# A change to a kernel

A Trainium2 kernel in Tile. Each change is traced through the code before it is run; then its result is given, and at the end why.

## The inputs

From the reference program:

~~~python
kernel_name = 'mk_prb_d2_jaxref_r4_6b225a'
~~~

The reference program's inputs, by name, type and shape:

~~~text
L0_attn_x: float32 [2, 2048, 256]
L0_attn_c_attn_w: float32 [256, 768]
L0_attn_c_attn_b: float32 [768]
L0_attn_c_proj_w: float32 [256, 256]
L0_attn_c_proj_b: float32 [256]
L0_ffn_ln_g: float32 [256]
L0_ffn_ln_b: float32 [256]
L0_ffn_abel_w: float32 [256, 256]
L0_ffn_abel_b: float32 [256]
L0_ffn_gate_w_moe: float32 [256, 8]
L0_ffn_gate_b_moe: float32 [8]
L0_ffn_w1: float32 [8, 256, 1024]
L0_ffn_b1: float32 [8, 1024]
L0_ffn_w2: float32 [8, 1024, 256]
L0_ffn_b2: float32 [8, 256]
L0_ffn_gens: float32 [3, 256, 256]
L0_ffn_mix_w: float32 [512, 1]
L0_ffn_mix_b: float32 [1]
L1_attn_in_proj_w: float32 [1024, 256]
L1_attn_conv_w: float32 [512, 1, 4]
L1_attn_conv_b: float32 [512]
L1_attn_x_proj_w: float32 [48, 512]
L1_attn_dt_proj_w: float32 [512, 16]
L1_attn_dt_proj_b: float32 [512]
L1_attn_A_log: float32 [512, 16]
L1_attn_D: float32 [512]
L1_attn_out_proj_w: float32 [256, 512]
L1_ffn_weight: float32 [256, 256]
L1_ffn_alpha: float32 [1]
L1_ffn_bias: float32 [256]
~~~

## The kernel

This version passes the check below. Parts that the changes do not touch are left out, as marked.

~~~python
from contextlib import ExitStack
import numpy as np
import concourse.bass as bass
import concourse.tile as tile
from concourse import mybir
from concourse.masks import make_identity
from concourse._compat import with_exitstack
F32 = mybir.dt.float32
AF = mybir.ActivationFunctionType
ALU = mybir.AluOpType
AX = mybir.AxisListType
PSUM = bass.MemoryType.PSUM
DRAM = bass.MemoryType.DRAM
P = 128
B = 2
S = 2048
D = 256
NT = B * S // P
TPB = S // P
CH = 512
H = 16
HS = 16
NG = 4
E = 8
# ... lines 25 to 30 left out
DI = 512
NB = DI // P
DS = 16
DC = 4
DR = 16
# ... lines 36 to 39 left out
SQUARINGS = 18
# ... lines 41 to 43 left out
def _place(table, sizes):
    at = 0
# ... lines 46 to 80 left out
def tile_model(ctx: ExitStack, tc: tile.TileContext, t, out):
    nc = tc.nc
    const = ctx.enter_context(tc.tile_pool(name="const", bufs=1))
# ... lines 84 to 87 left out
    def col(name):
        a, z = _COLS[name]
        return cols[:, a:z]
    def row(name):
        a, z = _ROWS[name]
        return rows[:, a:z]
    ident = const.tile([P, P], F32, name="ident")
# ... lines 95 to 97 left out
    xa = const.tile([P, NT, D], F32, name="xa")
# ... lines 99 to 105 left out
    def stats_of(pool, src, n, name):
        st = pool.tile([P, n, 6], F32, tag="st", name=f"st_{name}")
        mv = pool.tile([P, n, 2], F32, tag="mv", name=f"mv_{name}")
# ... lines 109 to 120 left out
    out_tiles = out.rearrange("(n p) d -> p n d", p=P)
    QT = CH // P
    NCH = NT // QT
    with ExitStack() as c0:
# ... lines 125 to 131 left out
        with tc.tile_pool(name="x1", bufs=1) as x1p:
            xn1T = x1p.tile([P, 2, B * S], F32, name="xn1T")
            with tc.tile_pool(name="pa", bufs=2) as pa, tc.tile_pool(
                name="pa_w", bufs=1
            ) as pa_w, tc.tile_pool(name="pa_ps", bufs=4, space=PSUM) as pa_ps, tc.tile_pool(
                name="pa_pg", bufs=1, space=PSUM
            ) as pa_pg, tc.tile_pool(name="pa_pa", bufs=3, space=PSUM) as pa_pa:
                for c in range(NCH):
                    xg = xa[:, c * QT : (c + 1) * QT, :]
# ... lines 141 to 148 left out
                for c in range(NCH):
                    xg = xa[:, c * QT : (c + 1) * QT, :]
                    mv = stats_of(pa, xg, QT, f"a{c}")
# ... lines 152 to 158 left out
                    for k in range(2):
# ... lines 160 to 167 left out
                        nc.scalar.activation(
# ... lines 169 to 171 left out
                            scale=col("ln_g")[:, k : k + 1],
                            bias=col("ln_b")[:, k : k + 1],
# ... lines 174 to 205 left out
                    nc.gpsimd.tensor_tensor(
                        xg, xg, row("b_proj").unsqueeze(1).to_broadcast([P, QT, D]), ALU.add
# ... lines 208 to 213 left out
                nc.vector.tensor_tensor(
                    lg, logits, row("gate_b").unsqueeze(1).to_broadcast([P, NT, E]), ALU.add
                )
            routes = route(tc, row, ones, lg, n2_d, x_d, keep, stage)
            attention(tc, t, col, row, ident, ones, xn1T, xa, rot)
        experts(tc, t, col, row, ident, xa, rot, ab_d, x_d, y_d, routes)
    state_space(tc, t, col, row, ident, ones, xa, out_tiles, stats_of, rstd_of)
def exponentials(tc, t, row, ident, ones, pool, ps_pool, rot):
# ... lines 222 to 224 left out
    for k in range(2):
        nc.gpsimd.tensor_copy(eye[:, k, k * P : (k + 1) * P], ident)
    def product(lt, r, name):
        ps = ps_pool.tile([P, 2, D], F32, tag="misc", name=name)
        for m in range(2):
            for k in range(2):
                nc.tensor.matmul(
                    ps[:, m, :],
                    lhsT=lt[:, k, m * P : (m + 1) * P],
                    rhs=r[:, k, :],
                    start=(k == 0),
                    stop=(k == 1),
                )
        return ps
    def transposed(r, tag, bufs, name):
        ps = ps_pool.tile([P, 2, D], F32, tag="misc", name=f"{name}_ps")
        for m in range(2):
            for k in range(2):
                nc.tensor.transpose(
                    ps[:, k, m * P : (m + 1) * P], r[:, m, k * P : (k + 1) * P], ident
                )
        rt = pool.tile([P, 2, D], F32, tag=tag, bufs=bufs, name=name)
        nc.scalar.copy(rt, ps)
        return rt
    left = None
    for g in range(3):
        a = pool.tile([P, 2, D], F32, tag="ga", bufs=1, name=f"ga{g}")
        nc.sync.dma_start(a, t["gens"][g])
        at = pool.tile([P, 2, D], F32, tag="gat", bufs=1, name=f"gat{g}")
        nc.sync.dma_start(at, t["gens_t"][g])
        ab = pool.tile([P, 2, D], F32, tag="r", bufs=2, name=f"ab{g}")
        nc.scalar.activation(ab, a, AF.Abs)
        ps = ps_pool.tile([P, 2, D], F32, tag="misc", name=f"nrm{g}")
# ... lines 258 to 261 left out
        yield
        on = pool.tile([P, SQUARINGS], F32, tag="on", bufs=1, name=f"on{g}")
        nc.vector.tensor_scalar(on, row("thr"), norm, None, ALU.is_lt)
# ... lines 265 to 268 left out
        scale = down[:, SQUARINGS - 1 : SQUARINGS]
# ... lines 270 to 276 left out
        yield
        nc.vector.tensor_scalar(at, at, scale, None, ALU.mult)
        nc.vector.tensor_scalar(a, a, scale, 1.0 / TERMS, ALU.mult, ALU.mult)
        r = pool.tile([P, 2, D], F32, tag="r", bufs=2, name=f"r{g}")
        nc.vector.tensor_tensor(r, a, eye, ALU.add)
        yield
        for k in range(TERMS - 1, 0, -1):
            ps = product(at, r, f"h{g}_{k}")
            r = pool.tile([P, 2, D], F32, tag="r", bufs=2, name=f"r{g}_{k}")
            nc.vector.scalar_tensor_tensor(r, ps, 1.0 / k, eye, ALU.mult, ALU.add)
            yield
        rt = transposed(r, "rt", 1, f"rt{g}")
        yield
        for i in range(SQUARINGS):
            j = SQUARINGS - 1 - i
            ps = product(rt, r, f"q{g}_{i}")
            keep = pool.tile([P, 2, D], F32, tag="ga", bufs=1, name=f"keep{g}_{i}")
            nc.scalar.activation(keep, r, AF.Copy, scale=off[:, j : j + 1])
            r = pool.tile([P, 2, D], F32, tag="r", bufs=2, name=f"r{g}_q{i}")
            nc.vector.scalar_tensor_tensor(r, ps, on[:, j : j + 1], keep, ALU.mult, ALU.add)
            yield
            if i < SQUARINGS - 1:
                rt = transposed(r, "rt", 1, f"rt{g}_{i}")
                yield
        if g == 0:
            left = transposed(r, "left", 1, "left0")
        elif g == 1:
            ps = product(r, left, "left1_ps")
            left = pool.tile([P, 2, D], F32, tag="left", bufs=1, name="left1")
            nc.scalar.copy(left, ps)
        else:
            ps = product(left, r, "rot_ps")
            nc.scalar.copy(rot, ps)
        yield
def attention(tc, t, col, row, ident, ones, xn1T, xa, rot):
    nc = tc.nc
    NJ = S // CH
    QT = CH // P
    HC = CH // 2
    BF = mybir.dt.bfloat16
    with ExitStack() as ctx:
        w = ctx.enter_context(tc.tile_pool(name="at_w", bufs=1))
        qk = ctx.enter_context(tc.tile_pool(name="at_qk", bufs=3))
        vp = ctx.enter_context(tc.tile_pool(name="at_v", bufs=2))
        pp = ctx.enter_context(tc.tile_pool(name="at_p", bufs=3))
        sm = ctx.enter_context(tc.tile_pool(name="at_s", bufs=2))
        ex = ctx.enter_context(tc.tile_pool(name="at_e", bufs=1))
        ps_s = ctx.enter_context(tc.tile_pool(name="at_ps", bufs=3, space=PSUM))
        ps_v = ctx.enter_context(tc.tile_pool(name="at_pv", bufs=1, space=PSUM))
        ps_m = ctx.enter_context(tc.tile_pool(name="at_pm", bufs=1, space=PSUM))
        wq = w.tile([P, 2, NG, P], F32, name="wq")
        nc.sync.dma_start(wq, t["wq"])
        wk = w.tile([P, 2, NG, P], F32, name="wk")
        nc.sync.dma_start(wk, t["wk"])
# ... lines 331 to 340 left out
        nc.gpsimd.tensor_copy(identb, ident)
        masks = []
        for step, name in ((1, "mask_qk"), (-1, "mask_kq")):
# ... lines 344 to 354 left out
            masks.append(mask)
# ... lines 356 to 358 left out
        for i in range(2):
            pl = w.tile([P, QT, NG, 32], F32, name=f"place{i}")
            nc.gpsimd.memset(pl, 0.0)
            places.append(pl)
        def project(b, g):
            u = f"{b}_{g}"
            qT = qk.tile([P, S], F32, tag="qT", name=f"qT_{u}")
            kT = qk.tile([P, S], F32, tag="kT", name=f"kT_{u}")
            made = {"qT": qT, "kT": kT}
            def steps():
                for c in range(NJ // 2):
                    for dst, wt, bias in ((qT, wq, "bq"), (kT, wk, "bk")):
                        ps = ps_s.tile([P, 2, CH], F32, tag="sc", name=f"{bias}_{u}_{c}")
                        for h in range(2):
                            at = b * S + (2 * c + h) * CH
                            for k in range(2):
                                nc.tensor.matmul(
                                    ps[:, h, :],
                                    lhsT=wt[:, k, g, :],
                                    rhs=xn1T[:, k, at : at + CH],
                                    start=(k == 0),
                                    stop=(k == 1),
                                )
                        nc.scalar.activation(
                            dst[:, 2 * c * CH : (2 * c + 2) * CH],
                            ps.rearrange("p h c -> p (h c)"),
                            AF.Identity,
                            bias=col(bias)[:, g : g + 1],
                        )
                        yield
            return made, steps()
        def project_v(b, g, made):
            u = f"{b}_{g}"
            v = made["v"] = vp.tile([P, TPB, NG, 32], F32, tag="v", name=f"v_{u}")
# ... lines 393 to 395 left out
            for i in range(TPB):
                at = b * S + i * P
                for k in range(2):
                    nc.tensor.matmul(
                        ps[:, i],
                        lhsT=xn1T[:, k, at : at + P],
# ... lines 402 to 405 left out
            bv = row("bv")[:, g * GW : (g + 1) * GW].rearrange("p (j i) -> p j i", i=HS)
            for j in range(NG):
                nc.vector.tensor_tensor(
                    v[:, :, j, 0:HS],
                    ps[:, :, j * HS : (j + 1) * HS],
                    bv[:, j : j + 1, :].to_broadcast([P, TPB, HS]),
                    ALU.add,
                )
        def maxima(b, g, made):
            qT, kT = made["qT"], made["kT"]
            for j in range(NJ):
                u = f"{b}_{g}_{j}"
                best = sm.tile([P, QT, NG, NJ], F32, tag="best", name=f"best_{u}")
                for i in range(QT):
                    qs = slice(j * CH + i * P, j * CH + (i + 1) * P)
                    for c in range(j + 1):
                        n = CH if c < j else (i + 1) * P
                        for pr in range(2):
                            ps = ps_s.tile([P, 2, CH], F32, tag="sc", name=f"m_{u}_{i}_{c}_{pr}")
# ... lines 425 to 445 left out
                            if (i, c, pr) == (QT - 1, j, 1):
# ... lines 447 to 450 left out
                                pt = ps_m.tile([P, CH], F32, tag="misc", name=f"mt_{u}")
                                for q in range(QT):
                                    nc.tensor.transpose(
                                        pt[:, q * P : (q + 1) * P],
                                        pl[:, q].rearrange("p j i -> p (j i)"),
                                        ident,
                                    )
                                js = slice(j * CH, (j + 1) * CH)
                                nc.vector.tensor_tensor(qT[:, js], qT[:, js], pt, ALU.add)
                            yield
        def attend(b, g, made, attn):
            qT, kT, v = made["qT"], made["kT"], made["v"]
# ... lines 463 to 476 left out
            def finish(j, pv):
                u = f"{b}_{g}_{j}"
                raw = sm.tile([P, 2, HC], F32, tag="raw", bufs=1, name=f"raw_{u}")
                nc.scalar.copy(raw, pv)
                tr = ps_m.tile([P, 2, 2, 2, 2, 32], F32, tag="misc", name=f"tr_{u}")
                for pr in range(2):
                    for k in range(2):
                        nc.tensor.transpose(
                            tr[:, pr, k].rearrange("p h f i -> p (h f i)"),
                            raw[:, pr, k * P : (k + 1) * P],
                            ident,
# ... lines 488 to 490 left out
                for pr in range(2):
                    for f in range(2):
                        n0 = 2 * f
                        c0 = (g * NG + 2 * pr) * HS
                        nc.vector.tensor_tensor(
                            attn[j][:, n0 : n0 + 2, c0 : c0 + 2 * HS].rearrange("p k (h i) -> p k h i", i=HS),
                            tr[:, pr, :, :, f, 0:HS],
                            inv[:, pr, :, :, f].unsqueeze(3).to_broadcast([P, 2, 2, HS]),
# ... lines 499 to 501 left out
            for j in range(NJ):
                if g == 0:
                    attn[j] = vp.tile([P, QT, D], F32, tag="attn", bufs=4, name=f"attn_{b}_{j}")
                pv = ps_v.tile([P, 2, HC], F32, tag="pv", name=f"pv_{b}_{g}_{j}")
                nc.tensor.matmul(
                    pv.rearrange("p a (b c) -> p (a b) c", c=P),
                    lhsT=zeros,
                    rhs=zeros.unsqueeze(1).to_broadcast([P, QT, P]),
# ... lines 510 to 512 left out
                for kb in range(QT * (j + 1)):
                    off = max(0, kb - QT * j) * P
                    for pr in (1, 0):
                        ps = ps_s.tile([P, 2, CH], F32, tag="sc", name=f"s_{b}_{g}_{j}_{kb}_{pr}")
                        pt = pp.tile([P, 2, CH], F32, tag="pt", name=f"p_{b}_{g}_{j}_{kb}_{pr}")
# ... lines 518 to 535 left out
                        nc.scalar.activation(
                            pt[:, :, off:CH], ps[:, :, off:CH], AF.Exp, scale=float(HS) ** -0.5
# ... lines 538 to 541 left out
                        yield
# ... lines 543 to 545 left out
                if g == NG - 1:
                    done.append(output(b, j, attn[j]))
        def output(b, j, attn):
            aT = sm.tile([P, 2, CH], F32, tag="aT", bufs=1, name=f"aT_{b}_{j}")
            for k in range(2):
                ps = ps_m.tile([P, CH], F32, tag="misc", name=f"aTp_{b}_{j}_{k}")
                for i in range(QT):
                    nc.tensor.transpose(
                        ps[:, i * P : (i + 1) * P], attn[:, i, k * P : (k + 1) * P], ident
                    )
                nc.scalar.copy(aT[:, k, :], ps)
                yield
            for c in range(2):
                po = ps_m.tile([P, 2, D], F32, tag="misc", name=f"po_{b}_{j}_{c}")
                for i in range(2):
                    at = (2 * c + i) * P
                    for k in range(2):
                        nc.tensor.matmul(
                            po[:, i, :],
                            lhsT=aT[:, k, at : at + P],
# ... lines 566 to 569 left out
                n0 = b * TPB + j * QT + 2 * c
                nc.vector.tensor_tensor(xa[:, n0 : n0 + 2, :], xa[:, n0 : n0 + 2, :], po, ALU.add)
                yield
        groups = [(b, g) for b in range(B) for g in range(NG)]
        rotate = exponentials(tc, t, row, ident, ones, ex, ps_m, rot)
        n_units = 2 * QT * NJ * (NJ + 1) // 2
        rot_every = len(groups) * n_units // (3 * (5 + TERMS - 1 + 2 * SQUARINGS))
        made, attn, done = {}, {}, []
        made[0], steps = project(*groups[0])
        for _ in steps:
            pass
        tick = 0
        for s in range(len(groups) + 1):
            ahead, first, second = iter(()), iter(()), iter(())
            if s + 1 < len(groups):
                made[s + 1], ahead = project(*groups[s + 1])
            if s < len(groups):
                first = maxima(*groups[s], made[s])
            if s > 0:
                second = attend(*groups[s - 1], made[s - 1], attn)
            if s < len(groups):
                project_v(*groups[s], made[s])
            for i in range(n_units):
                next(first, None)
                next(second, None)
                if i % (n_units // 6) == n_units // 12:
                    next(ahead, None)
                tick += 1
                if tick % rot_every == 0:
                    next(rotate, None)
                elif done and tick % rot_every == 1 and next(done[0], done) is done:
                    done.pop(0)
            for x in (first, second, ahead):
                for _ in x:
                    pass
        for x in (*done, rotate):
            for _ in x:
                pass
def route(tc, row, ones, lg, n2_d, x_d, keep, stage):
    nc = tc.nc
    full = [P, NT, E]
    wts = keep.tile([P, TOP, NT], F32, name="wts")
    slots = keep.tile([P, TOP, NT], mybir.dt.int32, name="slots")
    wrow = keep.tile([P, MT], mybir.dt.int32, name="wrow")
    who = keep.tile([P, MT], F32, name="who")
    with tc.tile_pool(name="rt", bufs=1) as gp, tc.tile_pool(name="rt_ps", bufs=1, space=PSUM) as pp:
        iota = row("iota").unsqueeze(1).to_broadcast(full)
        late = gp.tile([P, E], F32, name="late")
        nc.vector.tensor_scalar(late, row("iota"), float(E), None, ALU.add)
        late = late.unsqueeze(1).to_broadcast(full)
        tmp = gp.tile(full, F32, name="tmp")
        best, picks = [], []
        for i in range(TOP):
            m = gp.tile([P, NT], F32, name=f"best{i}")
            nc.vector.tensor_reduce(m, lg, AX.X, ALU.max)
            nc.vector.tensor_tensor(tmp, lg, m.unsqueeze(2).to_broadcast(full), ALU.is_equal)
            nc.vector.tensor_scalar(tmp, tmp, -float(E), None, ALU.mult)
            nc.vector.tensor_tensor(tmp, tmp, late, ALU.add)
            at = gp.tile([P, NT], F32, name=f"at{i}")
            nc.vector.tensor_reduce(at, tmp, AX.X, ALU.min)
            pick = gp.tile(full, F32, name=f"pick{i}")
            nc.vector.tensor_tensor(pick, iota, at.unsqueeze(2).to_broadcast(full), ALU.is_equal)
            best.append(m)
            picks.append(pick)
# ... lines 634 to 636 left out
        both = gp.tile(full, F32, name="both")
# ... lines 638 to 649 left out
        rank = pp.tile(full, F32, name="rank")
# ... lines 651 to 657 left out
        tot = pp.tile(full, F32, name="tot")
# ... lines 659 to 673 left out
        for i in range(KT // E):
            nc.vector.tensor_scalar(
                steps[:, i * E : (i + 1) * E], row("iota"), float(SL), float(i * E * SL), ALU.mult, ALU.add
            )
        over = gp.tile([P, E, KT], F32, name="over")
        nc.vector.tensor_tensor(
            over,
            upto[:, :, NT - 1 : NT].to_broadcast([P, E, KT]),
            steps.unsqueeze(1).to_broadcast([P, E, KT]),
            ALU.is_gt,
        )
        tiles = gp.tile([P, E], F32, name="tiles")
# ... lines 686 to 689 left out
        nc.vector.tensor_tensor(base, ends, tiles, ALU.subtract)
        nc.vector.tensor_scalar(base, base, float(SL), None, ALU.mult)
        place = gp.tile(full, F32, name="place")
        nc.vector.tensor_tensor(place, upto.rearrange("p e n -> p n e"), tot, ALU.subtract)
        nc.vector.tensor_tensor(place, place, rank, ALU.add)
        nc.vector.tensor_tensor(place, place, base.unsqueeze(1).to_broadcast(full), ALU.add)
        for i in range(TOP):
            nc.vector.tensor_tensor(tmp, place, picks[i], ALU.mult)
            at = gp.tile([P, NT], F32, name=f"slot{i}")
            nc.vector.tensor_reduce(at, tmp, AX.X, ALU.add)
            nc.vector.tensor_copy(slots[:, i, :], at)
# ... lines 701 to 703 left out
        nc.vector.tensor_tensor(
            past,
            ends[:, 0 : E - 1].unsqueeze(1).to_broadcast([P, MT, E - 1]),
            num.unsqueeze(2).to_broadcast([P, MT, E - 1]),
# ... lines 708 to 716 left out
        nc.vector.tensor_tensor(w2nd, best[1], best[0], ALU.subtract)
        nc.scalar.activation(w2nd, w2nd, AF.Exp)
# ... lines 719 to 721 left out
        for i in range(TOP):
            nc.vector.tensor_tensor(
                picks[i], picks[i], wts[:, i, :].unsqueeze(2).to_broadcast(full), ALU.mult
# ... lines 725 to 727 left out
    for n0 in range(0, NT, W):
        rows = stage.tile([P, W, D], F32, tag="rows", name=f"rows_{n0}")
        nc.sync.dma_start(rows, n2_d[:, n0 : n0 + W, :])
        for w in range(W):
            for i in range(TOP):
                nc.gpsimd.indirect_dma_start(
                    out=x_d[:, :],
                    out_offset=bass.IndirectOffsetOnAxis(
                        ap=slots[:, i, n0 + w : n0 + w + 1], axis=0
# ... lines 737 to 741 left out
def experts(tc, t, col, row, ident, xa, rot, ab_d, x_d, y_d, routes):
    nc = tc.nc
    wd, wts, slots, wrow, who = routes
    with ExitStack() as ctx:
        mp = ctx.enter_context(tc.tile_pool(name="mo", bufs=1))
# ... lines 747 to 750 left out
        nc.vector.tensor_tensor(
            hot,
            who.unsqueeze(2).to_broadcast([P, MT, E]),
            row("iota").unsqueeze(1).to_broadcast([P, MT, E]),
            ALU.is_equal,
        )
        b1 = col("b1").rearrange("p (e f) -> p f e", f=NF)
        part = mp.tile([P, MT, E], F32, name="part")
        for f in range(NF):
            nc.vector.tensor_tensor(
                part, hot, b1[:, f : f + 1, :].to_broadcast([P, MT, E]), ALU.mult
            )
            nc.vector.tensor_reduce(b1s[:, :, f], part, AX.X, ALU.add)
        with ExitStack() as c1:
            wp = c1.enter_context(tc.tile_pool(name="mo_w", bufs=3))
            hp = c1.enter_context(tc.tile_pool(name="mo_h", bufs=2))
            ps_x = c1.enter_context(tc.tile_pool(name="mo_px", bufs=2, space=PSUM))
            ps_h = c1.enter_context(tc.tile_pool(name="mo_ph", bufs=4, space=PSUM))
            ps_o = c1.enter_context(tc.tile_pool(name="mo_po", bufs=2, space=PSUM))
            w1v = t["w1"].rearrange("e p k f -> (e p) (k f)")
            w2v = t["w2"].rearrange("e p f d -> (e p) (f d)")
            for i in range(MT):
# ... lines 773 to 781 left out
                xg = hp.tile([P, 2, D], F32, tag="xg", name=f"xg_{i}")
                nc.sync.dma_start(
                    xg, x_d[i * SL : (i + 1) * SL, :].rearrange("(h p) d -> p h d", p=P)
                )
                px = ps_x.tile([P, 2, SL], F32, tag="x", name=f"px_{i}")
                for k in range(2):
                    for h in range(2):
                        nc.tensor.transpose(
                            px[:, k, h * P : (h + 1) * P], xg[:, h, k * P : (k + 1) * P], ident
                        )
                xT = hp.tile([P, 2, SL], F32, tag="xT", name=f"xT_{i}")
                for k in range(2):
                    nc.vector.tensor_scalar(
                        xT[:, k, :],
                        px[:, k, :],
                        col("ln_g")[:, k : k + 1],
                        col("ln_b")[:, k : k + 1],
# ... lines 799 to 802 left out
                for f in range(NF):
                    ph = ps_h.tile([P, SL], F32, tag="h", name=f"h_{i}_{f}")
# ... lines 805 to 812 left out
                    nc.scalar.activation(hT[:, f, :], ph, AF.Gelu, bias=b1s[:, i, f : f + 1])
# ... lines 814 to 828 left out
        with ExitStack() as c2:
            gp = c2.enter_context(tc.tile_pool(name="mo_y", bufs=4))
            fp = c2.enter_context(tc.tile_pool(name="mo_f", bufs=2))
            ps_f = c2.enter_context(tc.tile_pool(name="mo_pf", bufs=5, space=PSUM))
            ps_t = c2.enter_context(tc.tile_pool(name="mo_pt", bufs=3, space=PSUM))
            pb = ps_t.tile([P, 2, E], F32, tag="t", name="b2T_ps")
            for k in range(2):
                nc.tensor.transpose(pb[:, k, :], b2[:, k * P : (k + 1) * P], ident[0:E, 0:E])
# ... lines 837 to 844 left out
            for n0 in range(0, NT, W):
                ys = []
                for i in range(TOP):
                    y = gp.tile([P, W, D], F32, tag="y", name=f"y_{n0}_{i}")
                    for w in range(W):
                        nc.gpsimd.indirect_dma_start(
# ... lines 851 to 853 left out
                            in_offset=bass.IndirectOffsetOnAxis(
                                ap=slots[:, i, n0 + w : n0 + w + 1], axis=0
                            ),
                        )
                    ys.append(y)
                mo = fp.tile([P, W, D], F32, tag="mo", name=f"mo_{n0}")
                for w in range(W):
                    nc.scalar.activation(
                        mo[:, w, :], ys[0][:, w, :], AF.Copy, scale=wts[:, 0, n0 + w : n0 + w + 1]
                    )
                    nc.vector.scalar_tensor_tensor(
                        mo[:, w, :],
                        ys[1][:, w, :],
                        wts[:, 1, n0 + w : n0 + w + 1],
# ... lines 868 to 871 left out
                moT = fp.tile([P, 2, W * P], F32, tag="moT", name=f"moT_{n0}")
                for k in range(2):
                    pt = ps_t.tile([P, W * P], F32, tag="t", name=f"moT_{n0}_{k}")
                    for w in range(W):
                        nc.tensor.transpose(
                            pt[:, w * P : (w + 1) * P], mo[:, w, k * P : (k + 1) * P], ident
                        )
                    nc.scalar.copy(moT[:, k, :], pt)
                pw = ps_t.tile([E, W * P], F32, tag="t", name=f"wT_{n0}")
                for w in range(W):
                    nc.tensor.transpose(pw[:, w * P : (w + 1) * P], wd[:, n0 + w, :], ident)
                wT = fp.tile([E, W * P], F32, tag="wT", name=f"wTs_{n0}")
                nc.vector.tensor_copy(wT, pw)
                both = fp.tile([P, W, 2, D], F32, tag="both", name=f"both_{n0}")
                nc.sync.dma_start(both[:, :, 0, :], ab_d[:, n0 : n0 + W, :])
                for c in range(W // 2):
                    pn = ps_f.tile([P, 2, D], F32, tag="f", name=f"pn_{n0}_{c}")
# ... lines 889 to 891 left out
                            nc.tensor.matmul(
                                pn[:, i, :],
                                lhsT=moT[:, k, w * P : (w + 1) * P],
                                rhs=rot[:, k, :],
                                start=(k == 0),
                                stop=False,
                            )
                        nc.tensor.matmul(
                            pn[:, i, :], lhsT=wT[:, w * P : (w + 1) * P], rhs=b2r, start=False, stop=True
                        )
                    nc.vector.tensor_copy(both[:, 2 * c : 2 * c + 2, 1, :], pn)
                mixed = fp.tile([P, W, 2 * D], F32, tag="mixed", name=f"mixed_{n0}")
                nc.vector.tensor_tensor(
                    mixed,
                    both.rearrange("p w s d -> p w (s d)"),
                    row("mix_w").unsqueeze(1).to_broadcast([P, W, 2 * D]),
                    ALU.mult,
                )
                g = fp.tile([P, W], F32, tag="g", name=f"g_{n0}")
                nc.vector.tensor_reduce(g, mixed, AX.X, ALU.add)
                nc.scalar.activation(g, g, AF.Sigmoid, bias=row("mix_b"))
                diff = fp.tile([P, W, D], F32, tag="diff", name=f"diff_{n0}")
                nc.gpsimd.tensor_tensor(diff, both[:, :, 1, :], both[:, :, 0, :], ALU.subtract)
                nc.vector.tensor_tensor(diff, diff, g.unsqueeze(2).to_broadcast([P, W, D]), ALU.mult)
                nc.gpsimd.tensor_tensor(diff, diff, both[:, :, 0, :], ALU.add)
                nc.vector.tensor_tensor(xa[:, n0 : n0 + W, :], xa[:, n0 : n0 + W, :], diff, ALU.add)
def state_space(tc, t, col, row, ident, ones, xa, out_tiles, stats_of, rstd_of):
    nc = tc.nc
# ... lines 920 to 934 stand in the diff
        nc.sync.dma_start(w_x, t["x_proj"])
        w_dt = w.tile([DR, DI], F32, name="w_dt")
        nc.sync.dma_start(w_dt, t["dt_proj"])
        w_out = w.tile([P, NB, D], F32, name="w_out")
        nc.sync.dma_start(w_out, t["out_proj"])
# ... lines 940 to 946 stand in the diff
        part = w.tile([P, 1], F32, name="part")
        nc.vector.tensor_reduce(part, tern, AX.XY, ALU.add)
        ps = ps_m.tile([P, 1], F32, tag="mm", name="absum")
        nc.tensor.matmul(ps, lhsT=ones, rhs=part, start=True, stop=True)
        lim = w.tile([P, 2], F32, name="lim")
        nc.vector.tensor_scalar(lim[:, 0:1], ps, 1.0 / (D * D), 0.7, ALU.mult, ALU.mult)
        nc.vector.tensor_scalar(lim[:, 1:2], lim[:, 0:1], -1.0, None, ALU.mult)
        nc.vector.tensor_scalar(tern, wt, lim[:, 0:1], None, ALU.is_gt)
# ... lines 955 to 961 stand in the diff
            xg = xa[:, c * QT : (c + 1) * QT, :]
            for i in range(QT):
                nc.vector.bn_stats(st[:, i, :], xg[:, i, :])
                nc.vector.bn_aggr(mv[:, i, :], st[:, i, :])
            r = w.tile([P, QT], F32, name=f"r3_{c}")
# ... lines 967 to 973 stand in the diff
            cr = w.tile([P, DS, NB], F32, name=f"carry{b}")
            nc.gpsimd.memset(cr, 0.0)
            carry.append(cr)
# ... lines 977 to 1127 stand in the diff
def _columns(v):
    return np.ascontiguousarray(v.reshape(-1, P).T)
def _layout(i):
    f = {k: np.ascontiguousarray(v) for k, v in i.items()}
    dt = f["L0_attn_x"].dtype
    a = {"x": f["L0_attn_x"].reshape(B * S, D)}
    qkv, qkv_b = f["L0_attn_c_attn_w"], f["L0_attn_c_attn_b"]
    def spread(w):
        o = np.zeros((w.shape[0], NG, NG, 32), dt)
        o[..., :HS] = w.reshape(-1, NG, NG, HS)
        return o.reshape(-1, NG * P)
    a["wq"] = _blocks(spread(qkv[:, :D])).reshape(P, 2, NG, P)
    a["wk"] = _blocks(spread(qkv[:, D : 2 * D])).reshape(P, 2, NG, P)
    a["wv"] = _blocks(qkv[:, 2 * D :])
    a["w_proj"] = _blocks(np.ascontiguousarray(spread(np.ascontiguousarray(f["L0_attn_c_proj_w"].T)).T))
    bk = spread(qkv_b[None, D : 2 * D]).reshape(NG, NG, 32)
    bk[:, :, HS] = 1.0
    a["abel_w"] = _blocks(f["L0_ffn_abel_w"])
    a["gate_w"] = _blocks(f["L0_ffn_gate_w_moe"])
    a["w1"] = np.ascontiguousarray(f["L0_ffn_w1"].reshape(E, 2, P, DF).transpose(0, 2, 1, 3))
    a["w2"] = np.ascontiguousarray(f["L0_ffn_w2"].reshape(E, NF, P, D).transpose(0, 2, 1, 3))
    a["b2"] = f["L0_ffn_b2"]
    gens = f["L0_ffn_gens"]
    a["gens"] = np.ascontiguousarray(gens.reshape(3, 2, P, D).transpose(0, 2, 1, 3))
    a["gens_t"] = np.ascontiguousarray(gens.transpose(0, 2, 1).reshape(3, 2, P, D).transpose(0, 2, 1, 3))
    a["in_proj"] = _blocks(f["L1_attn_in_proj_w"].T)
    a["x_proj"] = _blocks(f["L1_attn_x_proj_w"].T)
    a["dt_proj"] = np.ascontiguousarray(f["L1_attn_dt_proj_w"].T)
    a["out_proj"] = _blocks(f["L1_attn_out_proj_w"].T)
    a["weight"] = _blocks(f["L1_ffn_weight"].T)
    cols = {
# ... lines 1159 to 1163 left out
        "conv_w": _blocks(f["L1_attn_conv_w"].reshape(DI, DC)).reshape(P, -1),
        "conv_b": _columns(f["L1_attn_conv_b"]),
        "dt_b": _columns(f["L1_attn_dt_proj_b"]),
# ... lines 1167 to 1169 left out
    rows = {
# ... lines 1171 to 1176 left out
        "bias": f["L1_ffn_bias"],
# ... lines 1178 to 1184 left out
def kernel(**inputs):
# ... lines 1186 to 1193 left out
    out = nc.dram_tensor("out_x", (B * S, D), F32, kind="ExternalOutput").ap()
# ... lines 1195 to 1197 left out
    return r.results[0]["out_x"].reshape(B, S, D)
~~~

## The check

Each version is built for the chip and then run in the instruction-level simulator with its race detector on. The run must end, and the outputs must be finite and agree with the reference within bounds. A version can fail by a data race, a semaphore race, a deadlock, NaN or inf, wrong values, a read of memory that it has not written, or a refusal by the build. The simulator fills memory that was never written with NaN and refuses most reads of bytes that still belong to an earlier tile. Tile gives a tile its slot at its first write; tiles of one tag take their slots in the order in which the code first writes them, while other ready work may be reordered; a deadlock over slots is found when the kernel is built. The race detector takes semaphore waits and drains, with what follows from them, as order. Queue order serves between TensorE's matmuls and transposes, except in the row-tile case below; on another engine it does not order a compute instruction's write after an earlier compute instruction's read, whatever the distance. It also counts as data races, when nothing orders them, two engines on one PSUM bank and 32-partition quadrant, reads included; two matmuls from different row tiles of one tiling mode into one bank and quadrant; and two Pool instructions in which different Q7 cores both read or both write the same 16 partitions, the cores being counted from each operand's start partition. A wait on an engine's compute instruction covers its earlier compute instructions. Most reads of SBUF or PSUM bytes last written under another tensor's name are refused, padding included.

## Change 1, to the kernel above

~~~diff
--- before.py
+++ after.py
@@ -920,15 +920,18 @@
     NC = S // CH
     QT = CH // P
     NPER = 2
+    full = [P, NB, CH]
     with ExitStack() as ctx:
         w = ctx.enter_context(tc.tile_pool(name="ss_w", bufs=1))
         one = ctx.enter_context(tc.tile_pool(name="ss_1", bufs=1))
         two = ctx.enter_context(tc.tile_pool(name="ss_2", bufs=2))
-        bcp = ctx.enter_context(tc.tile_pool(name="ss_bc", bufs=2))
-        wk = ctx.enter_context(tc.tile_pool(name="ss_k", bufs=5))
+        bcp = ctx.enter_context(tc.tile_pool(name="ss_bc", bufs=3))
+        wk = ctx.enter_context(tc.tile_pool(name="ss_k", bufs=2))
         dr = ctx.enter_context(tc.tile_pool(name="ss_d", bufs=2, space=DRAM))
         ps_y = ctx.enter_context(tc.tile_pool(name="ss_py", bufs=1, space=PSUM))
-        ps_m = ctx.enter_context(tc.tile_pool(name="ss_pm", bufs=4, space=PSUM))
+        ps_a = ctx.enter_context(tc.tile_pool(name="ss_pa", bufs=2, space=PSUM))
+        ps_b = ctx.enter_context(tc.tile_pool(name="ss_pb", bufs=1, space=PSUM))
+        ps_m = ctx.enter_context(tc.tile_pool(name="ss_pm", bufs=1, space=PSUM))
         w_in = w.tile([P, 2, 2 * DI], F32, name="w_in")
         nc.sync.dma_start(w_in, t["in_proj"])
         w_x = w.tile([P, NB, DR + 2 * DS], F32, name="w_x")
@@ -940,7 +943,10 @@
         a_neg = w.tile([P, NB * DS], F32, name="a_neg")
         nc.scalar.activation(a_neg, col("a_log"), AF.Exp)
         nc.vector.tensor_scalar(a_neg, a_neg, -1.0, None, ALU.mult)
-        wt = w.tile([P, 2, D], F32, name="wt")
+        taps = w.tile([P, NB * DC, P], F32, name="taps")
+        for k in range(NB * DC):
+            nc.vector.tensor_scalar(taps[:, k, :], ident, col("conv_w")[:, k : k + 1], None, ALU.mult)
+        wt = one.tile([P, 2, D], F32, tag="k", name="wt")
         nc.sync.dma_start(wt, t["weight"])
         tern = w.tile([P, 2, D], F32, name="tern")
         nc.scalar.activation(tern, wt, AF.Abs)
@@ -955,7 +961,7 @@
         nc.vector.tensor_scalar(wt, wt, lim[:, 1:2], None, ALU.is_lt)
         nc.vector.tensor_tensor(tern, tern, wt, ALU.subtract)
         nc.vector.tensor_scalar(tern, tern, row("alpha"), None, ALU.mult)
-        mvs, rs = [], []
+        nms, rs = [], []
         for c in range(NT // QT):
             mv = w.tile([P, QT, 2], F32, name=f"mv3_{c}")
             st = one.tile([P, QT, 6], F32, tag="st", bufs=2, name=f"st3_{c}")
@@ -967,7 +973,9 @@
             nc.vector.tensor_scalar(r, mv[:, :, 1], EPS, None, ALU.add)
             nc.scalar.activation(r, r, AF.Sqrt)
             nc.vector.reciprocal(r, r)
-            mvs.append(mv)
+            nm = w.tile([P, QT], F32, name=f"nm3_{c}")
+            nc.vector.scalar_tensor_tensor(nm, mv[:, :, 0], -1.0, r, ALU.mult, ALU.mult)
+            nms.append(nm)
             rs.append(r)
         carry, tail = [], []
         for b in range(B):
@@ -977,151 +985,207 @@
             tl = w.tile([P, NB, DC - 1], F32, name=f"tail{b}")
             nc.gpsimd.memset(tl, 0.0)
             tail.append(tl)
-        def work(name):
-            return wk.tile([P, NB, CH], F32, tag="wk", name=name)
-        for c in range(NC):
-            for b in range(B):
-                u = f"{b}_{c}"
-                g = b * NC + c
-                n0 = g * QT
-                xg = xa[:, n0 : n0 + QT, :]
-                n3 = one.tile([P, QT, D], F32, tag="n3", name=f"n3_{u}")
+        def project(m, xnT, name):
+            ps = ps_m.tile([P, CH], F32, tag="mm", name=name)
+            for k in range(2):
+                nc.tensor.matmul(
+                    ps,
+                    lhsT=w_in[:, k, m * P : (m + 1) * P],
+                    rhs=xnT[:, k, :],
+                    start=(k == 0),
+                    stop=(k == 1),
+                )
+            return ps
+        def before(c, b, m_):
+            u = f"{b}_{c}"
+            g = b * NC + c
+            n0 = g * QT
+            xg = xa[:, n0 : n0 + QT, :]
+            n3 = one.tile([P, QT, D], F32, tag="k", name=f"n3_{u}")
+            for i in range(QT):
+                nc.scalar.activation(
+                    n3[:, i, :],
+                    xg[:, i, :],
+                    AF.Identity,
+                    scale=rs[g][:, i : i + 1],
+                    bias=nms[g][:, i : i + 1],
+                )
+            nc.gpsimd.tensor_tensor(
+                xg, xg, row("bias").unsqueeze(1).to_broadcast([P, QT, D]), ALU.add
+            )
+            yield
+            xnT = m_["xnT"] = two.tile([P, 2, CH], F32, tag="xnT", name=f"xnT_{u}")
+            for k in range(2):
+                ps = ps_m.tile([P, CH], F32, tag="mm", name=f"tr_{u}_{k}")
                 for i in range(QT):
-                    nc.vector.tensor_scalar(
-                        n3[:, i, :],
-                        xg[:, i, :],
-                        mvs[g][:, i, 0:1],
-                        rs[g][:, i : i + 1],
-                        ALU.subtract,
-                        ALU.mult,
+                    nc.tensor.transpose(
+                        ps[:, i * P : (i + 1) * P], n3[:, i, k * P : (k + 1) * P], ident
                     )
-                nc.gpsimd.tensor_tensor(
-                    xg, xg, row("bias").unsqueeze(1).to_broadcast([P, QT, D]), ALU.add
-                )
-                xnT = two.tile([P, 2, CH], F32, tag="xnT", name=f"xnT_{u}")
-                for k in range(2):
-                    ps = ps_m.tile([P, CH], F32, tag="mm", name=f"tr_{u}_{k}")
-                    for i in range(QT):
-                        nc.tensor.transpose(
-                            ps[:, i * P : (i + 1) * P], n3[:, i, k * P : (k + 1) * P], ident
-                        )
-                    nc.scalar.copy(xnT[:, k, :], ps)
-                xr = one.tile([P, NB, CH + DC - 1], F32, tag="xr", name=f"xr_{u}")
-                nc.gpsimd.tensor_copy(xr[:, :, 0 : DC - 1], tail[b])
-                zs = two.tile([P, NB, CH], F32, tag="zs", name=f"zs_{u}")
-                for m in range(2 * NB):
-                    ps = ps_m.tile([P, CH], F32, tag="mm", name=f"in_{u}_{m}")
+                nc.scalar.copy(xnT[:, k, :], ps)
+                yield
+            xr = one.tile([P, NB, CH + DC - 1], F32, tag="xr", name=f"xr_{u}")
+            nc.gpsimd.tensor_copy(xr[:, :, 0 : DC - 1], tail[b])
+            for m in range(NB):
+                nc.scalar.copy(xr[:, m, DC - 1 :], project(m, xnT, f"in_{u}_{m}"))
+                yield
+            xs = m_["xs"] = two.tile(full, F32, tag="xs", name=f"xs_{u}")
+            for m in range(NB):
+                ps = ps_m.tile([P, CH], F32, tag="mm", name=f"cv_{u}_{m}")
+                for k in range(DC):
+                    nc.tensor.matmul(
+                        ps,
+                        lhsT=taps[:, m * DC + k, :],
+                        rhs=xr[:, m, k : k + CH],
+                        start=(k == 0),
+                        stop=(k == DC - 1),
+                    )
+                nc.scalar.activation(xs[:, m, :], ps, AF.Identity, bias=col("conv_b")[:, m : m + 1])
+                yield
+            nc.gpsimd.tensor_copy(tail[b], xr[:, :, CH:])
+            nc.scalar.activation(xs, xs, AF.Silu)
+            yield
+            ps = ps_m.tile([DR + 2 * DS, CH], F32, tag="mm", name=f"xp_{u}")
+            for m in range(NB):
+                nc.tensor.matmul(
+                    ps, lhsT=w_x[:, m, :], rhs=xs[:, m, :], start=(m == 0), stop=(m == NB - 1)
+                )
+            xp = m_["xp"] = two.tile([DR + 2 * DS, CH], F32, tag="xp", name=f"xp_sb_{u}")
+            nc.scalar.copy(xp, ps)
+            c_d = m_["c_d"] = dr.tile([DS, CH], F32, tag="c_d", name=f"c_d_{u}")
+            nc.sync.dma_start(c_d, xp[DR + DS :, :])
+            yield
+            dt = m_["dt"] = two.tile(full, F32, tag="dt", name=f"dt_{u}")
+            for m in range(NB):
+                ps = ps_m.tile([P, CH], F32, tag="mm", name=f"dt_{u}_{m}")
+                nc.tensor.matmul(
+                    ps, lhsT=w_dt[:, m * P : (m + 1) * P], rhs=xp[0:DR, :], start=True, stop=True
+                )
+                nc.scalar.activation(
+                    dt[:, m, :], ps, AF.Identity, bias=col("dt_b")[:, m : m + 1]
+                )
+                yield
+            dx = m_["dx"] = two.tile(full, F32, tag="dx", name=f"dx_{u}")
+            s1, s2 = dx, one.tile(full, F32, tag="k", name=f"s2_{u}")
+            nc.scalar.activation(s1, dt, AF.Abs)
+            nc.scalar.activation(s1, s1, AF.Exp, scale=-1.0)
+            nc.scalar.activation(s2, s1, AF.Identity, bias=1.0)
+            yield
+            nc.vector.scalar_tensor_tensor(s1, s2, 1.0, s1, ALU.subtract, ALU.subtract)
+            nc.scalar.activation(s2, s2, AF.Ln)
+            yield
+            nc.gpsimd.tensor_tensor(s2, s2, s1, ALU.subtract)
+            yield
+            nc.vector.scalar_tensor_tensor(dt, dt, 0.0, s2, ALU.max, ALU.add)
+            yield
+            nc.gpsimd.tensor_tensor(dx, dt, xs, ALU.mult)
+            yield
+        def after(c, b, m_, y, zs):
+            u = f"{b}_{c}"
+            n0 = (b * NC + c) * QT
+            xs, xnT = m_["xs"], m_["xnT"]
+            for m in range(NB):
+                nc.vector.scalar_tensor_tensor(
+                    xs[:, m, :], xs[:, m, :], col("d")[:, m : m + 1], y[:, m, :], ALU.mult, ALU.add
+                )
+            yield
+            nc.gpsimd.tensor_tensor(zs, xs, zs, ALU.mult)
+            yield
+            yield
+            for h in range(2):
+                ps = ps_m.tile([P, 2, D], F32, tag="mm", name=f"out_{u}_{h}")
+                for i in range(2):
+                    ts = slice((2 * h + i) * P, (2 * h + i + 1) * P)
                     for k in range(2):
                         nc.tensor.matmul(
-                            ps,
-                            lhsT=w_in[:, k, m * P : (m + 1) * P],
-                            rhs=xnT[:, k, :],
-                            start=(k == 0),
-                            stop=(k == 1),
-                        )
-                    if m < NB:
-                        nc.scalar.copy(xr[:, m, DC - 1 :], ps)
-                    else:
-                        nc.scalar.activation(zs[:, m - NB, :], ps, AF.Silu)
-                cv = work(f"cv_{u}")
-                for m in range(NB):
-                    cw = col("conv_w")[:, m * DC : (m + 1) * DC]
-                    nc.vector.tensor_scalar(
-                        cv[:, m, :],
-                        xr[:, m, 0:CH],
-                        cw[:, 0:1],
-                        col("conv_b")[:, m : m + 1],
-                        ALU.mult,
-                        ALU.add,
-                    )
-                    for k in range(1, DC):
-                        nc.vector.scalar_tensor_tensor(
-                            cv[:, m, :], xr[:, m, k : k + CH], cw[:, k : k + 1], cv[:, m, :], ALU.mult, ALU.add
-                        )
-                nc.gpsimd.tensor_copy(tail[b], xr[:, :, CH:])
-                xs = two.tile([P, NB, CH], F32, tag="xs", name=f"xs_{u}")
-                nc.scalar.activation(xs, cv, AF.Silu)
-                ps = ps_m.tile([DR + 2 * DS, CH], F32, tag="mm", name=f"xp_{u}")
+                            ps[:, i, :], lhsT=xnT[:, k, ts], rhs=tern[:, k, :], start=(k == 0), stop=False
+                        )
+                    for m in range(NB):
+                        nc.tensor.matmul(
+                            ps[:, i, :],
+                            lhsT=zs[:, m, ts],
+                            rhs=w_out[:, m, :],
+                            start=False,
+                            stop=(m == NB - 1),
+                        )
+                ns = slice(n0 + 2 * h, n0 + 2 * h + 2)
+                nc.vector.tensor_tensor(xa[:, ns, :], xa[:, ns, :], ps, ALU.add)
+                yield
+            nc.sync.dma_start(out_tiles[:, n0 : n0 + QT, :], xa[:, n0 : n0 + QT, :])
+        def gate(u, m_, zs):
+            for m in range(NB):
+                nc.scalar.copy(zs[:, m, :], project(NB + m, m_["xnT"], f"z_{u}_{m}"))
+                yield
+            nc.scalar.activation(zs, zs, AF.Silu)
+            yield
+        units = [(c, b) for c in range(NC) for b in range(B)]
+        made = {}
+        for _ in before(*units[0], made):
+            pass
+        outputs = iter(())
+        for at, (c, b) in enumerate(units):
+            m_ = made
+            made, upcoming = {}, iter(())
+            if at + 1 < len(units):
+                upcoming = before(*units[at + 1], made)
+            u = f"{b}_{c}"
+            dt, dx, xp = m_["dt"], m_["dx"], m_["xp"]
+            def product(n):
+                bb = ps_b.tile([P, CH], F32, tag="b", name=f"bb_{u}_{n}")
+                nc.tensor.matmul(
+                    bb,
+                    lhsT=ident[0 : DR + DS, DR + n : DR + n + 1].to_broadcast([DR + DS, P]),
+                    rhs=xp[0 : DR + DS, :],
+                    start=True,
+                    stop=True,
+                )
+                uh = wk.tile(full, F32, tag="uh", name=f"uh_{u}_{n}")
+                nc.vector.tensor_tensor(uh, dx, bb.unsqueeze(1).to_broadcast(full), ALU.mult)
+                return uh
+            def summed(y, n, hh):
                 for m in range(NB):
                     nc.tensor.matmul(
-                        ps, lhsT=w_x[:, m, :], rhs=xs[:, m, :], start=(m == 0), stop=(m == NB - 1)
+                        y[:, m, :], lhsT=ident, rhs=hh[:, m, :], start=(n == 0), stop=(n == DS - 1)
                     )
-                xp = two.tile([DR + 2 * DS, CH], F32, tag="xp", name=f"xp_sb_{u}")
-                nc.vector.tensor_copy(xp, ps)
-                bc_d = dr.tile([2 * DS, CH], F32, tag="bc_d", name=f"bc_d_{u}")
-                nc.sync.dma_start(bc_d, xp[DR:, :])
-                dt = two.tile([P, NB, CH], F32, tag="dt", name=f"dt_{u}")
+            bc = last = y = zs = None
+            gating = iter(())
+            uh = product(0)
+            for n in range(DS):
+                if n % NPER == 0:
+                    bc = bcp.tile([P, NPER, CH], F32, tag="bc", name=f"bc_{u}_{n}")
+                    nc.sync.dma_start(bc, m_["c_d"][n : n + NPER, :].partition_broadcast(P))
+                hh = wk.tile(full, F32, tag="hh", bufs=3, name=f"hh_{u}_{n}")
                 for m in range(NB):
-                    ps = ps_m.tile([P, CH], F32, tag="mm", name=f"dt_{u}_{m}")
-                    nc.tensor.matmul(
-                        ps, lhsT=w_dt[:, m * P : (m + 1) * P], rhs=xp[0:DR, :], start=True, stop=True
+                    k = m * DS + n
+                    da = ps_a.tile([P, CH], F32, tag="da", name=f"da_{u}_{n}_{m}")
+                    nc.scalar.activation(da, dt[:, m, :], AF.Exp, scale=a_neg[:, k : k + 1])
+                    nc.vector.tensor_tensor_scan(
+                        hh[:, m, :], da, uh[:, m, :], carry[b][:, n, m : m + 1], ALU.mult, ALU.add
                     )
-                    nc.scalar.activation(
-                        dt[:, m, :], ps, AF.Identity, bias=col("dt_b")[:, m : m + 1]
-                    )
-                s1, s2 = work(f"s1_{u}"), work(f"s2_{u}")
-                nc.vector.scalar_tensor_tensor(s1, dt, -1.0, dt, ALU.mult, ALU.max)
-                nc.scalar.activation(s1, s1, AF.Exp, scale=-1.0)
-                nc.vector.tensor_scalar(s2, s1, 1.0, None, ALU.add)
-                nc.vector.scalar_tensor_tensor(s1, s2, 1.0, s1, ALU.subtract, ALU.subtract)
-                nc.scalar.activation(s2, s2, AF.Ln)
-                nc.vector.tensor_tensor(s2, s2, s1, ALU.subtract)
-                nc.vector.scalar_tensor_tensor(dt, dt, 0.0, s2, ALU.max, ALU.add)
-                dx = two.tile([P, NB, CH], F32, tag="dx", name=f"dx_{u}")
-                nc.gpsimd.tensor_tensor(dx, dt, xs, ALU.mult)
-                y = ps_y.tile([P, NB, CH], F32, tag="y", name=f"y_{u}")
-                bc = None
-                for n in range(DS):
-                    if n % NPER == 0:
-                        bc = bcp.tile([P, 2, NPER, CH], F32, tag="bc", name=f"bc_{u}_{n}")
-                        nc.sync.dma_start(
-                            bc,
-                            bc_d.rearrange("(s n) c -> s n c", s=2)[:, n : n + NPER, :].partition_broadcast(P),
-                        )
-                    i = n % NPER
-                    full = [P, NB, CH]
-                    da, uh = work(f"da_{u}_{n}"), work(f"uh_{u}_{n}")
-                    for m in range(NB):
-                        nc.scalar.activation(
-                            da[:, m, :], dt[:, m, :], AF.Exp, scale=a_neg[:, m * DS + n : m * DS + n + 1]
-                        )
-                    nc.vector.tensor_tensor(uh, dx, bc[:, 0, i : i + 1, :].to_broadcast(full), ALU.mult)
-                    hh = work(f"hh_{u}_{n}")
-                    for m in range(NB):
-                        nc.vector.tensor_tensor_scan(
-                            hh[:, m, :], da[:, m, :], uh[:, m, :], carry[b][:, n, m : m + 1], ALU.mult, ALU.add
-                        )
-                    nc.scalar.copy(carry[b][:, n, :], hh[:, :, CH - 1])
-                    nc.gpsimd.tensor_tensor(hh, hh, bc[:, 1, i : i + 1, :].to_broadcast(full), ALU.mult)
-                    for m in range(NB):
-                        nc.tensor.matmul(
-                            y[:, m, :], lhsT=ident, rhs=hh[:, m, :], start=(n == 0), stop=(n == DS - 1)
-                        )
-                yg = work(f"yg_{u}")
-                for m in range(NB):
-                    nc.vector.scalar_tensor_tensor(
-                        yg[:, m, :], xs[:, m, :], col("d")[:, m : m + 1], y[:, m, :], ALU.mult, ALU.add
-                    )
-                nc.gpsimd.tensor_tensor(yg, yg, zs, ALU.mult)
-                for h in range(2):
-                    ps = ps_m.tile([P, 2, D], F32, tag="mm", name=f"out_{u}_{h}")
-                    for i in range(2):
-                        at = slice((2 * h + i) * P, (2 * h + i + 1) * P)
-                        for k in range(2):
-                            nc.tensor.matmul(
-                                ps[:, i, :], lhsT=xnT[:, k, at], rhs=tern[:, k, :], start=(k == 0), stop=False
-                            )
-                        for m in range(NB):
-                            nc.tensor.matmul(
-                                ps[:, i, :],
-                                lhsT=yg[:, m, at],
-                                rhs=w_out[:, m, :],
-                                start=False,
-                                stop=(m == NB - 1),
-                            )
-                    ns = slice(n0 + 2 * h, n0 + 2 * h + 2)
-                    nc.vector.tensor_tensor(xa[:, ns, :], xa[:, ns, :], ps, ALU.add)
-                nc.sync.dma_start(out_tiles[:, n0 : n0 + QT, :], xg)
+                if n + 1 < DS:
+                    uh = product(n + 1)
+                nc.gpsimd.tensor_copy(carry[b][:, n, :], hh[:, :, CH - 1])
+                nc.gpsimd.tensor_tensor(
+                    hh, hh, bc[:, n % NPER : n % NPER + 1, :].to_broadcast(full), ALU.mult
+                )
+                next(outputs, None)
+                if n == 0:
+                    y = ps_y.tile(full, F32, tag="y", name=f"y_{u}")
+                else:
+                    summed(y, n - 1, last)
+                last = hh
+                if n == 8:
+                    zs = one.tile(full, F32, tag="zs", name=f"zs_{u}")
+                    gating = gate(u, m_, zs)
+                next(gating, None)
+                for _ in range(2):
+                    next(upcoming, None)
+            summed(y, DS - 1, last)
+            for x in (gating, upcoming):
+                for _ in x:
+                    pass
+            outputs = after(c, b, m_, y, zs)
+        for _ in outputs:
+            pass
 def _blocks(a):
     k, m = a.shape
     return np.ascontiguousarray(a.reshape(k // P, P, m).transpose(1, 0, 2))
~~~

### Trace

**Step 1. The diff, hunk by hunk.**
- Pools: `full` is added. `bcp` goes from 2 to 3 buffers and `wk` from 5 to 2. PSUM `ps_m` goes from 4 to 1; `ps_a` (2) and `ps_b` (1) are new.
- Weights: `taps` [P,16,128] is built on Vector from `ident` and `conv_w`. `wt` moves to pool `one`, tag `k`.
- Stats: `mvs` becomes `nms`, holding -mean·r.
- Main loop: split into generators `before`, `gate` and `after`, interleaved with the scan over n. Tags: `k`, `xnT`, `xr`, `xs`, `xp`, `c_d`, `dt`, `dx`, `zs`, `uh`, `hh`, `bc`, `da`, `b`, `mm`, `y`.
- Convolution: now four matmuls per block. B is broadcast by a matmul with a broadcast identity column. C comes through DRAM `c_d`.

**Step 2. PSUM banks.** `y` is 4·512·4 = 8 KiB, so 4 banks. `da` takes 2, `b` 1 and `mm` 1, which totals 8. The fit is exact.

**Step 3. SBUF growth, compared with the version that fits.** Removed per partition: `wt` 2048, `n3` 4096, two old `zs` 16384, two old `bc` 16384, which is 38912. Added: `taps` 8192, `k` 8192, one `zs` 8192, three `bc` of 4096 (12288), which is 36864, plus eight small `nm3` tiles (1024 even if each takes 128 bytes). `wk` was 5·8192 = 40960 and is now 2·8192 + 3·8192 = 40960. The total shrinks, so space is not the fault.

**Step 4. Arithmetic of the new forms.** `nm` = (mean·-1)·r, and Identity gives r·x + nm, the old normalisation. `taps[:, m*DC+k]` is diag(conv_w) and `rhs=xr[:, m, k : k + CH]` is the old shifted window; the bias follows in Identity, then Silu. In `product`, column DR+n of `ident[0:32]` selects row 16+n of `xp`, which is B_n; `xp[0:32]` was written by the scalar copy. C rows are `xp[32:48]`, sent to `c_d`. Softplus keeps the same terms with |dt| by `AF.Abs`. The values agree.

**Step 5. Operand legality.** `uh` on Vector reads `dx` (SBUF) and `bb` (PSUM), so one PSUM input. The scan reads `da` in PSUM and `uh` in SBUF. The Pool operations touch only `hh`, `bc`, `carry`, `dx`, `zs` and `xa`, all SBUF. PSUM writes by Scalar (`da`) are fp32. No operand breaks a rule here.

**Step 6. Tag `k`, one buffer.** First writes run `wt`, `n3`, `s2`, `n3`, `s2`. `wt` is last read in the `tern` subtract, before any `before`. `n3` is last read by the transposes of steps 2 and 3, and `s2` is first written many yields later. `s2` is last read in the `dt` update, before the next unit's `n3`. Each earlier tile is finished in code order before the next begins.

**Step 7. Tags `y`, `zs`, `xs` across units.** In unit u+1, `next(outputs, None)` at n=0 emits the reads of `y(u)`; `y(u+1)` is first written at n=1 by `summed(y, 0, last)`. `zs(u)` is read in `after` up to the out matmuls; with yields after `xs`, after the Pool multiply and one bare yield, h=0 is emitted at n=3 and h=1 at n=4. `zs(u+1)` appears at n=8. For `xs`, `before` yields once for `n3`, twice for `tr` and four times for `xr`, so the eighth `next` (second of n=3) first writes `xs(u+2)`; `after` reads `xs(u)` last at n=1. All three close.

**Step 8. Tag `xnT`, two buffers: who still needs the oldest?** `after` holds `xs, xnT = m_["xs"], m_["xnT"]` and reads it in `lhsT=xnT[:, k, ts]`, emitted at n=3 and n=4 of the following unit. Trips:
- Before the loop, `before(units[0])` writes `xnT` 0, slot A.
- at=0: `outputs` is empty; `upcoming` writes `xnT` 1, slot B, at n=0.
- at=1: `outputs` is `after` of unit 0 and `upcoming` is `before(units[2])`. At n=0, `next(outputs)` emits only the `xs` update. Then two `next(upcoming)` follow: the first does `n3` and the bias, the second transposes into `tr_…_0` and emits `nc.scalar.copy(xnT[:, k, :], ps)`, the first write of `xnT` 2.

`xnT` 1 is still needed by unit 1's `gate` from n=8, so `xnT` 2 can only have slot A. Slot A is freed when every reader of `xnT` 0 is done, including the out matmuls emitted at n=3 and n=4. Three tiles are live on two slots.

**Step 9. Can the scheduler run those out matmuls ahead of the blocked copy?** Other ready work may be reordered, so lateness in the code alone is not fatal. The out matmuls write `ps = ps_m.tile([P, 2, D], F32, tag="mm", name=f"out_{u}_{h}")`, and `mm` now has one slot. In the code's order of first writes on `mm`, `tr` 0 of unit 2 precedes unit 0's `out` tiles. `tr` 0 takes the slot with its transposes and is released only by the copy into `xnT` 2. The ring is:
- the copy needs slot A;
- slot A needs unit 0's out matmuls;
- they need the `mm` slot, after `tr` 0;
- `tr` 0 needs the copy.

No printed line breaks it: `xnT` carries no `bufs` override, and `two` is `bufs=2`. There are NC·B = 8 units, so at=1 does have an upcoming unit.

**Step 10. Remaining places.** `uh` on two slots: `product(n+1)` follows the scans that read `uh(n)`, and `uh(n-1)` is finished. `hh` on three slots: `last` is consumed by `summed` one trip later. `dt`, `dx` and `xp` of unit u are last used within unit u, and their slots are reused in unit u+1. `bc` pairs rotate over three slots with readers emitted in turn. None of these adds a ring.

**Step 11. Weighing.** Arithmetic, banks, space and operand rules hold. The ring over `xnT` and `mm` does not depend on timing and is met at the second unit, when slots are assigned during the build, before anything is simulated. The forecast is a deadlock over tile slots.

Verdict before the run: it deadlocks (chance of passing: 4 in 100).

### Result

The version deadlocked.

~~~text
DeadlockException: Deadlock detected!
Tile xr_1_1_18032 (needed by I-18033, InstTensorCopy from kernel.py::1027) is waiting for a slot of tag 'xr' of pool 'ss_1' (bufs=1); all of that tag's slots are held by xr_0_1_17499.
Tile tr_0_1_1_17493 (needed by I-17494, InstMatmult from kernel.py::1021) is waiting for a slot of tag 'mm' of pool 'ss_pm' (bufs=1); all of that tag's slots are held by tr_0_1_0_17463.
Tile xnT_0_1_17462 (needed by I-17468, InstTensorCopy from kernel.py::1024) is waiting for a slot of tag 'xnT' of pool 'ss_2' (bufs=2); all of that tag's slots are held by xnT_0_0_16837, xnT_1_0_16959.
If the tiles on a line above must be live at the same time, raise bufs= for their tag or give some of them another tag.
  line 1259, in kernel: with tile.TileContext(nc) as tc:
~~~

## Trying a fix

Steps 8 and 9 found this ring. In the message, xnT_0_1 is xnT 2, stopped by held xnT_0_0 and xnT_1_0; tr_0_1_0 keeps the only mm slot, so unit 0's out tiles cannot run. The xr_1_1 line follows downstream. Starting upcoming at n=4 puts both out tiles first without a third xnT buffer.

~~~diff
--- before.py
+++ after.py
@@ -1178,5 +1178,5 @@
                     gating = gate(u, m_, zs)
                 next(gating, None)
-                for _ in range(2):
+                for _ in range(2 if n >= 4 else 0):
                     next(upcoming, None)
             summed(y, DS - 1, last)
~~~

At n=4, next(outputs) emits h=1 before upcoming begins, so mm and the old xnT slot close in code order. The generator before has 22 yields, and trips 4 to 15 give 24 calls, so it still ends inside the scan loop. Space and PSUM banks are unchanged. The gate of the current unit starts at n=8 and finds zs free. The remaining risk is a race or wrong value hidden by the build failure; the printed code shows none. Chance of passing: 88 in 100.

The patched version passed the check.

The pass confirms the ring and that the moved start breaks it; the patched version was not run on a chip. The patch cures the fault. It moves the code of `before` out of trips 0 to 3 of the scan loop, including its first step, which touches neither `xnT` nor `mm`. Other ready work may still be reordered. The run does not show which trip is the earliest workable one. No other place needs mending.

## Why change 1 failed

The deciding rule is the check's: tiles of one tag take slots in the code's order of first writes, so ready out matmuls cannot overtake an earlier tile of `mm`. Before the change, each unit's out matmuls stood in its own loop body, ahead of the next unit's transposes, so two `xnT` slots sufficed.

On a chip. The build stops while the instructions are being ordered, so no program exists and nothing reaches a chip.

The trace in hindsight. Steps 8 and 9 decided it. The doubt of step 9, whether reordering could rescue the blocked copy, is settled: it could not.

Step 5 is false in "The Pool operations touch only `hh`, `bc`, `carry`, `dx`, `zs` and `xa`": Pool also touches `xr`, `tail`, `s2`, `dt`, `xs` and `row("bias")`. All are SBUF operands, so that conclusion stands.

Step 7 counts the eighth `next` at n=3. That holds for the failing version; in the patched version it falls at n=7, still after the last read of the old `xs`. The pass agrees with the trace's view that step 10 holds no further ring.

To carry over. When a software-pipelining change moves a tile's last reader into the next iteration, count the live tiles of its tag at the next first write, and check whether the late readers need a slot of another tag whose slots are all held by, or go first to, work that waits for the blocked writer. Here that tag had one slot, but the same ring can form over a tag with several. Starting the next producer after those readers can break the ring without another buffer.
